# Reordered per-tile steps on the vector and GpSimd engines in a fused cross-attention and FFN kernel

A Trainium2 kernel in raw Bass, reviewed for correctness before it was run.

## The reference

~~~python
import numpy as np
import jax
import jax.numpy as jnp
def _softmax(x, axis=-1):
    return jax.nn.softmax(x, axis=axis)
def _gelu(x):
    return jax.nn.gelu(x, approximate=True)
def _silu(x):
    return jax.nn.silu(x)
def _sigmoid(x):
    return jax.nn.sigmoid(x)
def _layernorm(x, axis=-1, eps=1e-05):
    m = jnp.mean(x, axis=axis, keepdims=True)
    v = jnp.var(x, axis=axis, keepdims=True)
    return (x - m) / jnp.sqrt(v + eps)
def _scatter_add(tgt, idx, src, axis=0):
    return tgt.at[idx].add(src)
def _segment_sum(src, seg, n):
    return jax.ops.segment_sum(src, seg, n)
kernel_name = 'mk_xattn_ffn_d1_seqx_r4_524858'
def setup_inputs(seed: int=0):
    np.random.seed(seed)
    _w = jnp.asarray
    def _rec_inputs():
        import jax
        import jax.numpy as jnp
        _rk = jax.random.key(seed)
        x = -0.000125 + 0.9999 * jax.random.normal(jax.random.fold_in(_rk, 1), (2, 1024, 256), jnp.float32)
        _lenS = 1024 - jax.random.randint(jax.random.fold_in(_rk, 7), (2,), 0, max(1, 1024 // 4) + 1, jnp.int32)
        _lenS2 = 77 - jax.random.randint(jax.random.fold_in(_rk, 8), (2,), 0, max(1, 77 // 4) + 1, jnp.int32)
        _ctx_768P = jax.random.normal(jax.random.fold_in(_rk, 11), (2, 16, 192), jnp.float32)
        _ctx_768c = jax.random.dirichlet(jax.random.fold_in(_rk, 511), 0.3 * jnp.ones((16,), jnp.float32), (2, 77))
        _ctx_768t = jnp.einsum('bsk,bkd->bsd', _ctx_768c, _ctx_768P)
        _ctx_768t = _ctx_768t * jax.lax.rsqrt(jnp.mean(jnp.square(_ctx_768t)) + 1e-12) * 0.953939
        ctx_768 = -0.000191848 + 0.999787 * (_ctx_768t + 0.3 * jax.random.normal(jax.random.fold_in(_rk, 611), (2, 77, 192), jnp.float32))
        return (x, ctx_768)
    x, ctx_768 = _rec_inputs()
    def _L0_xattn_setup():
        import jax, jax.numpy as jnp
        import numpy as np
        NUM_HEADS = 8
        DIM_HEAD = 128
        SCALE = DIM_HEAD ** (-0.25)
        key = jax.random.key(seed)
        ks = jax.random.split(key, 7)
        B, Tq, Dq = (8, 1024, 256)
        Tk, Dc = (256, 192)
        inner = NUM_HEADS * DIM_HEAD
        s = lambda d: 1.0 / np.sqrt(d)
        return {'x': jax.random.normal(ks[0], (B, Tq, Dq), jnp.float32), 'context': jax.random.normal(ks[1], (B, Tk, Dc), jnp.float32), 'Wq': jax.random.normal(ks[2], (Dq, inner), jnp.float32) * s(Dq), 'Wk': jax.random.normal(ks[3], (Dc, inner), jnp.float32) * s(Dc), 'Wv': jax.random.normal(ks[4], (Dc, inner), jnp.float32) * s(Dc), 'Wo': jax.random.normal(ks[5], (inner, Dq), jnp.float32) * s(inner), 'bo': jnp.zeros((Dq,), jnp.float32)}
    _L0_xattn_all = _L0_xattn_setup()
    _L0_xattn_in = {k: v for k, v in _L0_xattn_all.items() if k in ('Wq', 'Wk', 'Wv', 'Wo', 'bo')}
    del _L0_xattn_all
    def _L0_ffn_setup():
        import jax, jax.numpy as jnp
        import numpy as np
        D_MODEL = 256
        EXPERT_DIM = 128
        N_EXPERTS = 8
        TOP_K = 2
        def _sq_relu(h):
            return jnp.square(jax.nn.relu(h))
        key = jax.random.key(seed)
        ks = jax.random.split(key, 6)
        s = 0.02
        x = jax.random.normal(ks[0], (2, 512, D_MODEL), dtype=jnp.float32)
        Ws1 = jax.random.normal(ks[1], (D_MODEL, EXPERT_DIM), dtype=jnp.float32) * s
        Ws2 = jax.random.normal(ks[2], (EXPERT_DIM, D_MODEL), dtype=jnp.float32) * s
        W1 = jax.random.normal(ks[3], (N_EXPERTS, D_MODEL, EXPERT_DIM), dtype=jnp.float32) * s
        W2 = jax.random.normal(ks[4], (N_EXPERTS, EXPERT_DIM, D_MODEL), dtype=jnp.float32) * s
        Wr = jax.random.normal(ks[5], (D_MODEL, N_EXPERTS), dtype=jnp.float32) * s
        return {'x': x, 'Ws1': Ws1, 'Ws2': Ws2, 'W1': W1, 'W2': W2, 'Wr': Wr}
    _L0_ffn_all = _L0_ffn_setup()
    _L0_ffn_in = {k: v for k, v in _L0_ffn_all.items() if k in ('Ws1', 'Ws2', 'W1', 'W2', 'Wr')}
    del _L0_ffn_all
    return {'x': x, 'ctx_768': ctx_768, 'L0_xattn_Wq': _L0_xattn_in['Wq'], 'L0_xattn_Wk': _L0_xattn_in['Wk'], 'L0_xattn_Wv': _L0_xattn_in['Wv'], 'L0_xattn_Wo': _L0_xattn_in['Wo'], 'L0_xattn_bo': _L0_xattn_in['bo'], 'L0_ffn_Ws1': _L0_ffn_in['Ws1'], 'L0_ffn_Ws2': _L0_ffn_in['Ws2'], 'L0_ffn_W1': _L0_ffn_in['W1'], 'L0_ffn_W2': _L0_ffn_in['W2'], 'L0_ffn_Wr': _L0_ffn_in['Wr']}
def reference(x, ctx_768, L0_xattn_Wq, L0_xattn_Wk, L0_xattn_Wv, L0_xattn_Wo, L0_xattn_bo, L0_ffn_Ws1, L0_ffn_Ws2, L0_ffn_W1, L0_ffn_W2, L0_ffn_Wr):
    import jax
    import jax.numpy as jnp
    def _L0_xattn_ref(x, context, Wq, Wk, Wv, Wo, bo):
        import jax, jax.numpy as jnp
        import numpy as np
        NUM_HEADS = 8
        DIM_HEAD = 128
        SCALE = DIM_HEAD ** (-0.25)
        B, Tq, _ = x.shape
        Tk = context.shape[1]
        h, C = (NUM_HEADS, DIM_HEAD)
        q = (x @ Wq).reshape(B, Tq, h, C) * SCALE
        k = (context @ Wk).reshape(B, Tk, h, C) * SCALE
        v = (context @ Wv).reshape(B, Tk, h, C)
        attn = jax.nn.softmax(jnp.einsum('bqhc,bkhc->bhqk', q, k), axis=-1)
        out = jnp.einsum('bhqk,bkhc->bqhc', attn, v).reshape(B, Tq, h * C)
        return out @ Wo + bo
    def _L0_ffn_ref(x, Ws1, Ws2, W1, W2, Wr):
        import jax, jax.numpy as jnp
        import numpy as np
        D_MODEL = 256
        EXPERT_DIM = 128
        N_EXPERTS = 8
        TOP_K = 2
        def _sq_relu(h):
            return jnp.square(jax.nn.relu(h))
        shape = x.shape
        xf = x.reshape(-1, D_MODEL)
        out_shared = _sq_relu(xf @ Ws1) @ Ws2
        logits = xf @ Wr
        top_vals, top_idx = jax.lax.top_k(logits, TOP_K)
        rw = jax.nn.softmax(top_vals.astype(jnp.float32), axis=-1).astype(x.dtype)
        onehot = jax.nn.one_hot(top_idx, N_EXPERTS, dtype=x.dtype)
        prob = jnp.einsum('tk,tke->te', rw, onehot)
        prob = jnp.trunc(prob)
        h = _sq_relu(jnp.einsum('td,edf->tef', xf, W1))
        y = jnp.einsum('tef,efd->ted', h, W2)
        out_routed = jnp.einsum('ted,te->td', y, prob)
        return (out_shared + out_routed).reshape(shape)
    x = x + _L0_xattn_ref(_layernorm(x, axis=-1), ctx_768, L0_xattn_Wq, L0_xattn_Wk, L0_xattn_Wv, L0_xattn_Wo, L0_xattn_bo)
    x = x + _L0_ffn_ref(_layernorm(x, axis=-1), L0_ffn_Ws1, L0_ffn_Ws2, L0_ffn_W1, L0_ffn_W2, L0_ffn_Wr)
    return x
_drawn_inputs = setup_inputs
def setup_inputs(seed=0):
    import zlib
    import numpy as np
    out = dict(_drawn_inputs(seed))
    spreads = {'L0_xattn_bo': (0.0, 0.1)}
    factors = {}
    for name, (base, spread) in spreads.items():
        noise = np.random.default_rng([zlib.crc32(name.encode()), seed]).standard_normal(out[name].shape)
        drawn = base * np.exp(spread * noise) if base else spread * noise
        out[name] = jnp.asarray(drawn.astype(out[name].dtype))
    for name, factor in factors.items():
        out[name] = (out[name] * factor).astype(out[name].dtype)
    return out
~~~

## The kernel before

This version passed the check below.

~~~python
from contextlib import ExitStack
import concourse.bass as bass
from concourse import mybir
from concourse.alu_op_type import AluOpType as ALU
F32 = mybir.dt.float32
F32R = mybir.dt.float32r
I32 = mybir.dt.int32
ACT = mybir.ActivationFunctionType
X = mybir.AxisListType.X
P = 128
EPS = 1e-5
def live(t, tiles):
    return not isinstance(t, int) or 0 <= t < tiles
def program(nc, x, x_t, ctx_t, wq_t, wk, wv, wo, bo, ws1, ws2, w1, w2, wr, out):
    B, TQ, D = x.shape
    TK = ctx_t.shape[1] // B
    DC = ctx_t.shape[0]
    H = wk.shape[1] // P
    E, _, FE = w1.shape
    DCH = D // P
    CP = DC // 2
    BK = B * TK
    HK = H * TK
    HALF = H // 2 * TK
    KC = -(-HK // P)
    KLAST = HK - (KC - 1) * P
    TILES = B * TQ // P
    NL = FE + E
    SCALE2 = float(P) ** -0.5
    assert B == 2 and FE == P and TILES % 4 == 0 and HALF <= 512 and KC == 5 and DCH == 2
    GATE_STEPS = 8
    PB = (KC - 1) * P
    XO = P
    HO = XO + D
    assert PB == 512 and HO + P == 512
    u_rows = nc.dram_tensor("u_rows", (B, HK, D), F32, kind="Internal").ap()
    with ExitStack() as ctx:
        def sb(name, shape, dt=F32):
            return ctx.enter_context(nc.sbuf_tensor(name, shape, dt))
        def psum(name, shape):
            return ctx.enter_context(nc.psum_tensor(name, shape, F32))
        def sem(name):
            return ctx.enter_context(nc.semaphore(name))
        ctx_sb = sb("ctx_sb", [CP, 2, BK])
        wk_sb = sb("wk_sb", [CP, 2, H * P])
        wv_sb = sb("wv_sb", [CP, 2, H * P])
        wqt_sb = sb("wqt_sb", [P, H, D])
        wq_mean = sb("wq_mean", [P, 2, H])
        wo_sb = sb("wo_sb", [P, H, D])
        kt_sb = sb("kt_sb", [P, H, BK])
        vt_sb = sb("vt_sb", [P, H, BK])
        a_hi = sb("a_hi", [P, DCH, B, HK], F32R)
        a_lo = sb("a_lo", [P, DCH, B, HK], F32R)
        u_stage = sb("u_stage", [TK, B, H, D])
        u_sb = sb("u_sb", [P, B, KC, D])
        u_hi = sb("u_hi", [P, B, KC - 1, D], F32R)
        u_lo = sb("u_lo", [P, B, KC - 1, D], F32R)
        bo_sb = sb("bo_sb", [P, D])
        wsr_sb = sb("wsr_sb", [P, DCH, NL])
        wsr_c = sb("wsr_c", [P, DCH, NL])
        ws2_sb = sb("ws2_sb", [P, D])
        ident = sb("ident", [P, P])
        mean_of = sb("mean_of", [P, P])
        pow_neg = sb("pow_neg", [P, 1])
        pow_pos = sb("pow_pos", [P, TILES])
        x_sb = sb("x_sb", [P, TILES, D])
        xt_sb = sb("xt_sb", [P, DCH, B, TQ])
        xb_sb = sb("xb_sb", [P, 2, D])
        x1_sb = sb("x1_sb", [P, TILES, D])
        y_sb = sb("y_sb", [P, TILES, D])
        xt_hi = sb("xt_hi", [P, 2, DCH, P], F32R)
        xt_lo = sb("xt_lo", [P, 2, DCH, P], F32R)
        probs = sb("probs", [P, 2, KC * P])
        pt_hi = sb("pt_hi", [P, PB], F32R)
        pt_lo = sb("pt_lo", [P, PB], F32R)
        g_sb = sb("g_sb", [P, HO + P])
        x1_tr = sb("x1_tr", [P, 2, D])
        h_relu = sb("h_relu", [P, 2, FE])
        h2 = sb("h2", [P, 2, FE])
        bn1 = sb("bn1", [P, 2, 6])
        bn2 = sb("bn2", [P, 2, 6])
        mv1 = sb("mv1", [P, 2, 2])
        mv2 = sb("mv2", [P, 2, 2])
        var1 = sb("var1", [P, 2])
        rstd1 = sb("rstd1", [P, 2])
        var2 = sb("var2", [P, 2])
        row_max = sb("row_max", [P, 2, H])
        neg_max = sb("neg_max", [P, 2, H])
        sums = sb("sums", [P, 2, H])
        recip = sb("recip", [P, 2, H])
        top8 = sb("top8", [P, 2, 8])
        rvar2 = sb("rvar2", [P, TILES])
        rstd2 = sb("rstd2", [P, TILES])
        logits = sb("logits", [P, TILES, E])
        gap = sb("gap", [P, TILES])
        gap_s = sb("gap_s", [P, TILES])
        gap_e = sb("gap_e", [P, TILES])
        gap_d = sb("gap_d", [P, TILES])
        gate = sb("gate", [P, TILES])
        gate_any = sb("gate_any", [P, 1])
        flag = sb("flag", [1, 1], I32)
        assert E == H and DCH * FE == D
        w1_sb = wqt_sb[:, :, :].rearrange("p e (c f) -> p e c f", c=DCH)
        w2_sb = wo_sb
        gate_e = sb("gate_e", [P, E])
        gate_max = sb("gate_max", [P, 1])
        r_bn = sb("r_bn", [P, 6])
        r_mv = sb("r_mv", [P, 2])
        xt_flat = xt_sb[:, 0, :, :].rearrange("p b n -> p (b n)")
        xn = x_sb[:, 0, :]
        xnt = x_sb[:, 1, :].rearrange("p (c n) -> p c n", c=DCH)
        hr = xt_flat[:, 0:E * P].rearrange("p (e n) -> p e n", e=E)
        s_ps = psum("s_ps", [P, 4, 512])
        g_ps = psum("g_ps", [P, 1024])
        o_ps = psum("o_ps", [P, 512])
        f_ps = psum("f_ps", [P, 512])
        routed_banks = [s_ps[:, 2, :], s_ps[:, 3, :], o_ps[:, :], f_ps[:, :]]
        once_banks = [g_ps[:, 0:512], g_ps[:, 512:1024], o_ps[:, :], f_ps[:, :]]
        ctx_in, wk_in, wsr_in, wv_in, wo_in, bo_in = (sem(n) for n in ("ctx_in", "wk_in", "wsr_in", "wv_in", "wo_in", "bo_in"))
        ws2_in = sem("ws2_in")
        wq_in = [sem(f"wq_in{i}") for i in range(2)]
        xt_in = [sem(f"xt_in{i}") for i in range(4)]
        x_in = [sem(f"x_in{i}") for i in range(4)]
        u_out = [sem(f"u_out{b}") for b in range(B)]
        u_in = [sem(f"u_in{b}") for b in range(B)]
        y_out = sem("y_out")
        w12_in = sem("w12_in")
        const_ready = sem("const_ready")
        fill_ready = sem("fill_ready")
        wmean_ready = sem("wmean_ready")
        kt_ready = sem("kt_ready")
        kt_copied = sem("kt_copied")
        vt_ready = sem("vt_ready")
        vt_copied = sem("vt_copied")
        wqs = sem("wqs")
        wq_ready = sem("wq_ready")
        a_ready = sem("a_ready")
        ahi_ready = sem("ahi_ready")
        alo_ready = sem("alo_ready")
        wsr_ready = sem("wsr_ready")
        u_ready = sem("u_ready")
        u_staged = [sem(f"u_staged{b}") for b in range(B)]
        uhi_ready = [sem(f"uhi_ready{b}") for b in range(B)]
        ulo_ready = [sem(f"ulo_ready{b}") for b in range(B)]
        bn1_done, mv1_done, var1_done = sem("bn1_done"), sem("mv1_done"), sem("var1_done")
        rstd1_done = sem("rstd1_done")
        xthi_first, xthi_done, xt_ready = sem("xthi_first"), sem("xthi_done"), sem("xt_ready")
        s_ready = sem("s_ready")
        max_done, negmax_ready = sem("max_done"), sem("negmax_ready")
        exp_done = sem("exp_done")
        recip_ready = sem("recip_ready")
        probs_ready = sem("probs_ready")
        xb_ready = sem("xb_ready")
        pt_done, g_done = sem("pt_done"), sem("g_done")
        pthi_ready, ptlo_ready = sem("pthi_ready"), sem("ptlo_ready")
        g_ready = sem("g_ready")
        o_ready = sem("o_ready")
        x1_ready = sem("x1_ready")
        x1_kept = sem("x1_kept")
        bn2_done, mv2_done, var2_done, rvar2_done = (sem(n) for n in ("bn2_done", "mv2_done", "var2_done", "rvar2_done"))
        f_ready = sem("f_ready")
        relu_done, h2_ready = sem("relu_done"), sem("h2_ready")
        top_done, logits_done = sem("top_done"), sem("logits_done")
        y_ready = sem("y_ready")
        gs = sem("gs")
        r_x, r_xt, r_xtc, r_h, r_hc, r_y, r_relu, r_acc, r_out, r_dve = (sem(n) for n in ("r_x", "r_xt", "r_xtc", "r_h", "r_hc", "r_y", "r_relu", "r_acc", "r_out", "r_dve"))
        def g_columns(t):
            if not isinstance(t, int):
                return 0, HO + P
            return (0 if t < TILES else XO if t == TILES else HO), (XO if t == 0 else HO if t == 1 else HO + P)
        x_rows = x.rearrange("b (n p) d -> p n b d", p=P)
        out_rows = out.rearrange("b (n p) d -> p n b d", p=P)
        xt_rows = x_t.rearrange("(c p) (b n) -> p c b n", p=P, b=B)
        y_pairs = y_sb[:, :, :].rearrange("p (n b) d -> p n b d", b=B)
        x_pairs = x_sb[:, :, :].rearrange("p (n b) d -> p n b d", b=B)
        NB = TQ // P
        GB = NB // 4
        def pairs(eng, first, last, step):
            with eng.Fori(first // 2, last // 2) as j:
                for par in range(2):
                    step(2 * j + par, par)
        def wait_apart(eng, semaphore, count):
            eng.wait_ge(const_ready, 4)
            eng.wait_ge(semaphore, count)
        block = ctx.enter_context(nc.Block())
        @block.sync
        def _(sp):
            sp.dma_start(ctx_sb[:, :, :], ctx_t.rearrange("(c p) n -> p c n", p=CP)).then_inc(ctx_in, 16)
            sp.dma_start(wv_sb[:, :, :], wv.rearrange("(c p) n -> p c n", p=CP)).then_inc(wv_in, 16)
            sp.dma_start(wo_sb[:, :, :], wo.rearrange("(h p) d -> p h d", p=P)).then_inc(wo_in, 16)
            sp.dma_start(wk_sb[:, :, :], wk.rearrange("(c p) n -> p c n", p=CP)).then_inc(wk_in, 16)
            for i in range(2):
                sp.dma_start(wqt_sb[:, i * H // 2:(i + 1) * H // 2, :],
                             wq_t.rearrange("(h p) d -> p h d", p=P)[:, i * H // 2:(i + 1) * H // 2, :]).then_inc(wq_in[i], 16)
            def load_x(i):
                for c in range(DCH):
                    sp.dma_start(xt_sb[:, c, :, i * GB * P:(i + 1) * GB * P],
                                 xt_rows[:, c, :, i * GB * P:(i + 1) * GB * P]).then_inc(xt_in[i], 16)
                for b in range(B):
                    sp.dma_start(x_pairs[:, i * GB:(i + 1) * GB, b, :], x_rows[:, i * GB:(i + 1) * GB, b, :]).then_inc(x_in[i], 16)
            load_x(0)
            sp.dma_start(wsr_sb[:, :, 0:FE], ws1.rearrange("(c p) f -> p c f", p=P)).then_inc(wsr_in, 16)
            sp.dma_start(wsr_sb[:, :, FE:NL], wr.rearrange("(c p) e -> p c e", p=P)).then_inc(wsr_in, 16)
            sp.dma_start(ws2_sb[:, :], ws2).then_inc(ws2_in, 16)
            sp.dma_start(bo_sb[:, :], bo.rearrange("(a d) -> a d", a=1).broadcast_to([P, D])).then_inc(bo_in, 16)
            for b in range(B):
                sp.wait_ge(u_staged[b], H // 2)
                sp.dma_start(u_rows[b].rearrange("(h k) d -> k h d", k=TK), u_stage[:, b, :, :]).then_inc(u_out[b], 16)
                if b == 0:
                    for i in range(1, 4):
                        load_x(i)
                sp.wait_ge(u_out[b], 16)
                sp.dma_start(u_sb[:, b, 0:KC - 1, :],
                             u_rows[b, 0:(KC - 1) * P, :].rearrange("(c p) d -> p c d", p=P)).then_inc(u_in[b], 16)
                sp.dma_start(u_sb[0:KLAST, b, KC - 1, :], u_rows[b, (KC - 1) * P:HK, :]).then_inc(u_in[b], 16)
            def keep_x1(k):
                sp.wait_ge(x1_ready, 2 * k + 2)
                sp.dma_start(x1_sb[:, bass.ds(2 * k, 2), :], x1_tr[:, :, :]).then_inc(x1_kept, 16)
            def store(k):
                sp.wait_ge(y_ready, 2 * k + 2)
                sp.dma_start(out_rows[:, k, :, :], y_sb[:, bass.ds(2 * k, 2), :]).then_inc(y_out, 16)
            keep_x1(0)
            with sp.Fori(1, NB) as k:
                keep_x1(k)
                store(k - 1)
            store(NB - 1)
            sp.wait_ge(y_out, 16 * NB)
            sp.wait_ge(gs, GATE_STEPS)
            any_open = sp.value_load(flag[0:1, 0:1], min_val=0, max_val=1)
            with sp.If(any_open > 0):
                sp.dma_start(w1_sb[:, :, :, :].rearrange("p e c f -> p (e c) f"),
                             w1.rearrange("e (c p) f -> p (e c) f", p=P)).then_inc(w12_in, 16)
                sp.dma_start(w2_sb[:, :, :], w2.rearrange("e p d -> p e d")).then_inc(w12_in, 16)
                with sp.Fori(0, NB) as k:
                    sp.wait_ge(r_acc, 2 * k + 2)
                    sp.dma_start(out_rows[:, k, :, :], y_sb[:, bass.ds(2 * k, 2), :]).then_inc(r_out, 16)
                sp.wait_ge(r_out, 16 * NB)
        @block.tensor
        def _(pe):
            def context_rows(w, ready, bank_free):
                for g in range(H // 2):
                    if bank_free is not None:
                        pe.wait_ge(bank_free, g + 1)
                    for h in (2 * g, 2 * g + 1):
                        for c in range(2):
                            mm = pe.matmul(s_ps[:, g, (h % 2) * BK:(h % 2 + 1) * BK], w[:, c, h * P:(h + 1) * P],
                                           ctx_sb[:, c, :], start=c == 0, stop=c == 1)
                    mm.then_inc(ready, 1)
            def make_a():
                for h in range(H):
                    pe.wait_ge(kt_copied, h // 2 + 1)
                    pe.wait_ge(wq_ready, h // (H // 2) + 1)
                    if h < 4:
                        pe.wait_ge(u_staged[0], h + 1)
                    else:
                        pe.wait_ge(alo_ready, h - 3)
                    for c in range(DCH):
                        mm = pe.matmul(once_banks[h % 4][:, c * BK:(c + 1) * BK], wqt_sb[:, h, c * P:(c + 1) * P],
                                       kt_sb[:, h, :], start=True, stop=True)
                    mm.then_inc(a_ready, 1)
            def make_u(b):
                for g in range(H // 2):
                    if b == 0:
                        pe.wait_ge(vt_copied, g + 1)
                    else:
                        pe.wait_ge(alo_ready, H - 3 + g)
                    for i in range(2):
                        h = 2 * g + i
                        mm = pe.matmul(once_banks[g][0:TK, i * D:(i + 1) * D], vt_sb[:, h, b * TK:(b + 1) * TK],
                                       wo_sb[:, h, :], start=True, stop=True)
                    mm.then_inc(u_ready, 1)
            def three(out_ap, hi, lo, rhs_hi, rhs_lo, first, last):
                pe.matmul(out_ap, hi, rhs_hi, start=first, stop=False)
                pe.matmul(out_ap, lo, rhs_hi, start=False, stop=False)
                return pe.matmul(out_ap, hi, rhs_lo, start=False, stop=last)
            def scores(t, par):
                pe.wait_ge(xt_ready, t + 1)
                if not isinstance(t, int) or t >= 2:
                    pe.wait_ge(exp_done, 2 * t - 2)
                for half in range(2):
                    if isinstance(t, int) and t == 0:
                        pe.wait_ge(alo_ready, (half + 1) * H // 2)
                    for c in range(DCH):
                        cols = slice(half * HALF, (half + 1) * HALF)
                        mm = three(s_ps[:, 2 * par + half, 0:HALF], xt_hi[:, par, c, :], xt_lo[:, par, c, :],
                                   a_hi[:, c, par, cols], a_lo[:, c, par, cols], c == 0, c == DCH - 1)
                mm.then_inc(s_ready, 1)
            def transposes(t, par):
                if live(t, TILES):
                    pe.wait_ge(probs_ready, 2 * t + 1)
                    for c in range(KC):
                        if (c + 1) * P > HALF and c * P <= HALF:
                            pe.wait_ge(probs_ready, 2 * t + 2)
                        to = g_ps[:, c * P:(c + 1) * P]
                        mm = pe.transpose(to, probs[:, par, c * P:(c + 1) * P], ident[:, :])
                        if c == KC - 2:
                            mm.then_inc(pt_done, 1)
                if live(t - 2, TILES):
                    pe.wait_ge(h2_ready, t - 1)
                    mm = pe.transpose(g_ps[:, PB + HO:PB + HO + P], h2[:, par, :], ident[:, :])
                if live(t - 1, TILES):
                    pe.wait_ge(x1_ready, t)
                    for c in range(DCH):
                        mm = pe.transpose(g_ps[:, PB + XO + c * P:PB + XO + (c + 1) * P],
                                          x1_tr[:, 1 - par, c * P:(c + 1) * P], ident[:, :])
                mm.then_inc(g_done, 1)
            def ffn(t, par):
                pe.wait_ge(g_ready, t + 1)
                if not isinstance(t, int) or t >= 2:
                    pe.wait_ge(logits_done, t - 1)
                if not isinstance(t, int) or t >= 3:
                    pe.wait_ge(y_ready, t - 2)
                if live(t - 2, TILES):
                    mm = pe.matmul(f_ps[:, 0:D], g_sb[:, HO:HO + P], ws2_sb[:, :], start=True, stop=True)
                if live(t - 1, TILES):
                    for c in range(DCH):
                        mm = pe.matmul(f_ps[:, D:D + NL], g_sb[:, XO + c * P:XO + (c + 1) * P], wsr_c[:, c, :],
                                       start=c == 0, stop=c == DCH - 1)
                mm.then_inc(f_ready, 1)
            def attention(t, par):
                if isinstance(t, int) and t < 2:
                    pe.wait_ge(uhi_ready[t], 1)
                    pe.wait_ge(ulo_ready[t], 1)
                pe.wait_ge(ptlo_ready, t + 1)
                for c in range(KC - 1):
                    three(o_ps[:, 0:D], pt_hi[:, c * P:(c + 1) * P], pt_lo[:, c * P:(c + 1) * P],
                          u_hi[:, par, c, :], u_lo[:, par, c, :], c == 0, False)
                pe.wait_ge(g_ready, t + 1)
                pe.matmul(o_ps[:, 0:D], g_sb[0:KLAST, 0:P], u_sb[0:KLAST, par, KC - 1, :],
                          start=False, stop=True).then_inc(o_ready, 1)
            def step(t, par):
                transposes(t, par)
                if live(t + 2, TILES):
                    scores(t + 2, par)
                if live(t - 1, TILES + 1):
                    ffn(t, par)
                if live(t, TILES):
                    attention(t, par)
            pe.wait_ge(ctx_in, 16)
            pe.wait_ge(wv_in, 16)
            context_rows(wv_sb, vt_ready, None)
            pe.wait_ge(wo_in, 16)
            make_u(0)
            pe.wait_ge(wk_in, 16)
            context_rows(wk_sb, kt_ready, vt_copied)
            make_a()
            scores(0, 0)
            make_u(1)
            scores(1, 1)
            pe.wait_ge(u_staged[1], H // 2)
            pe.wait_ge(const_ready, 4)
            pe.wait_ge(wsr_in, 32)
            pe.wait_ge(fill_ready, 2)
            for c in range(DCH):
                mm = pe.matmul(f_ps[:, 0:NL], mean_of[:, :], wsr_sb[:, c, :], start=c == 0, stop=c == DCH - 1)
            mm.then_inc(wmean_ready, 1)
            step(0, 0)
            pe.wait_ge(wsr_ready, 1)
            pe.wait_ge(ws2_in, 16)
            step(1, 1)
            pairs(pe, 2, TILES - 2, step)
            for t in range(TILES - 2, TILES + 2):
                step(t, t % 2)
            pe.wait_ge(gs, GATE_STEPS - 2)
            pe.matmul(o_ps[0:1, 0:1], gate_any[:, 0:1], mean_of[:, 0:1], start=True, stop=True).then_inc(gs, 1)
            pe.wait_ge(gs, GATE_STEPS)
            any_open = pe.value_load(flag[0:1, 0:1], min_val=0, max_val=1)
            with pe.If(any_open > 0):
                pe.wait_ge(w12_in, 32)
                with pe.Fori(0, TILES) as t:
                    pe.wait_ge(r_x, t + 1)
                    for c in range(DCH):
                        mm = pe.transpose(g_ps[:, c * P:(c + 1) * P], xn[:, c * P:(c + 1) * P], ident[:, :])
                    mm.then_inc(r_xt, 1)
                    pe.wait_ge(r_xtc, t + 1)
                    for e in range(E):
                        for c in range(DCH):
                            mm = pe.matmul(s_ps[:, e // 4, (e % 4) * P:(e % 4 + 1) * P], w1_sb[:, e, c, :], xnt[:, c, :],
                                           start=c == 0, stop=c == DCH - 1)
                    mm.then_inc(r_h, 1)
                    pe.wait_ge(r_hc, t + 1)
                    for e in range(E):
                        mm = pe.matmul(routed_banks[e // 2][:, (e % 2) * D:(e % 2 + 1) * D], hr[:, e, :], w2_sb[:, e, :],
                                       start=True, stop=True)
                    mm.then_inc(r_y, 1)
        @block.scalar
        def _(act):
            def copy_transposes(t, par):
                if live(t, TILES):
                    act.wait_ge(pt_done, t + 1)
                    act.activation(pt_hi[:, :], g_ps[:, 0:PB], ACT.Copy).then_inc(pthi_ready, 1)
                act.wait_ge(g_done, t + 1)
                lo, hi = g_columns(t)
                act.activation(g_sb[:, lo:hi], g_ps[:, PB + lo:PB + hi], ACT.Copy).then_inc(g_ready, 1)
            def exps(t, par, half):
                if half == 0:
                    act.wait_ge(negmax_ready, t + 1)
                for h in range(half * H // 2, (half + 1) * H // 2):
                    e = act.activation(probs[:, par, h * TK:(h + 1) * TK],
                                       s_ps[:, 2 * par + half, (h - half * H // 2) * TK:(h - half * H // 2 + 1) * TK],
                                       ACT.Exp, bias=neg_max[:, par, h:h + 1], scale=rstd1[:, par:par + 1],
                                       accum_out=sums[:, par, h:h + 1])
                e.then_inc(exp_done, 1)
            def relu(t, par):
                act.wait_ge(f_ready, t + 1)
                act.activation(h_relu[:, par, :], f_ps[:, D:D + FE], ACT.Relu).then_inc(relu_done, 1)
            def step(t, par):
                copy_transposes(t, par)
                if isinstance(t, int) and t == 0:
                    exps(1, 1, 0)
                if live(t + 1, TILES):
                    exps(t + 1, 1 - par, 1)
                if live(t - 1, TILES):
                    relu(t - 1, 1 - par)
                if live(t + 2, TILES):
                    exps(t + 2, par, 0)
            def hi_of_u(b):
                act.wait_ge(u_in[b], 32)
                act.activation(u_hi[:, b, :, :], u_sb[:, b, 0:KC - 1, :], ACT.Copy).then_inc(uhi_ready[b], 1)
            for g in range(H // 2):
                act.wait_ge(u_ready, g + 1)
                act.activation(u_stage[:, 0, 2 * g:2 * g + 2, :].rearrange("p h d -> p (h d)"),
                               once_banks[g][0:TK, 0:2 * D], ACT.Copy).then_inc(u_staged[0], 1)
            for g in range(H // 2):
                act.wait_ge(kt_ready, g + 1)
                act.activation(kt_sb[:, 2 * g:2 * g + 2, :].rearrange("p h n -> p (h n)"), s_ps[:, g, 0:2 * BK],
                               ACT.Copy, scale=SCALE2).then_inc(kt_copied, 1)
            for h in range(H):
                act.wait_ge(a_ready, h + 1)
                act.activation(a_hi[:, :, :, h * TK:(h + 1) * TK],
                               once_banks[h % 4][:, 0:DCH * BK].rearrange("p (c b k) -> p c b k", c=DCH, b=B),
                               ACT.Copy).then_inc(ahi_ready, 1)
            hi_of_u(0)
            exps(0, 0, 0)
            exps(0, 0, 1)
            step(0, 0)
            hi_of_u(1)
            step(1, 1)
            pairs(act, 2, TILES - 2, step)
            for t in range(TILES - 2, TILES + 2):
                step(t, t % 2)
            act.wait_ge(gs, 2)
            act.activation(gap_e[:, :], gap_s[:, :], ACT.Exp).then_inc(gs, 1)
            act.wait_ge(gs, GATE_STEPS)
            any_open = act.value_load(flag[0:1, 0:1], min_val=0, max_val=1)
            with act.If(any_open > 0):
                with act.Fori(0, TILES) as t:
                    act.wait_ge(r_xt, t + 1)
                    act.activation(xnt, g_ps[:, 0:D].rearrange("p (c n) -> p c n", c=DCH), ACT.Copy).then_inc(r_xtc, 1)
                    act.wait_ge(r_h, t + 1)
                    for i in range(2):
                        a = act.activation(hr[:, 4 * i:4 * i + 4, :].rearrange("p e n -> p (e n)"), s_ps[:, i, :], ACT.Relu)
                    a.then_inc(r_relu, 1)
        @block.gpsimd
        def _(pool):
            def turned_x(t, par):
                if isinstance(t, int) and t % (2 * GB) == 0:
                    pool.wait_ge(xt_in[t // (2 * GB)], 32)
                if not isinstance(t, int) or t >= 2:
                    pool.wait_ge(s_ready, t - 1)
                src = xt_sb[:, :, par, bass.ds((t // 2) * P if isinstance(t, int) else block_col(t, par), P)]
                if isinstance(t, int) and t < 2:
                    pool.tensor_copy(xt_hi[:, par, :, :], src).then_inc(xthi_first, 1)
                    pool.wait_ge(xthi_first, t + 1)
                else:
                    pool.tensor_copy(xt_hi[:, par, :, :], src).then_inc(xthi_done, 1)
                    wait_apart(pool, xthi_done, t - 1)
                pool.tensor_tensor(xt_lo[:, par, :, :], src, xt_hi[:, par, :, :].bitcast(F32), ALU.subtract).then_inc(xt_ready, 1)
            def block_col(t, par):
                return (t - par) * (P // 2)
            def rstd_x(t, par):
                pool.wait_ge(var1_done, t + 1)
                pool.tensor_tensor(rstd1[:, par:par + 1], var1[:, par:par + 1], pow_neg[:, :], ALU.pow).then_inc(rstd1_done, 1)
            def normalise(t, par, half):
                pool.wait_ge(recip_ready, 2 * t + half + 1)
                rows = probs[:, par, half * HALF:(half + 1) * HALF].rearrange("p (h k) -> p h k", k=TK)
                hs = slice(half * H // 2, (half + 1) * H // 2)
                pool.tensor_tensor(rows, rows, recip[:, par, hs].unsqueeze(2).broadcast_to([P, H // 2, TK]),
                                   ALU.mult).then_inc(probs_ready, 1)
            def step(t, par):
                normalise(t, par, 0)
                if live(t + 2, TILES):
                    turned_x(t + 2, par)
                if not isinstance(t, int) or 1 <= t < TILES - 1:
                    rstd_x(t + 1, 1 - par)
                normalise(t, par, 1)
                pool.tensor_tensor(xb_sb[:, par, :], x_sb[:, t, :], bo_sb[:, :], ALU.add).then_inc(xb_ready, 1)
            pool.memset(ident[:, :], 0.0).then_inc(const_ready, 1)
            pool.memset(pow_neg[:, :], -0.5).then_inc(const_ready, 1)
            pool.memset(pow_pos[:, :], 0.5).then_inc(const_ready, 1)
            pool.wait_ge(const_ready, 3)
            pool.affine_select(out=ident[:, :], in_=ident[:, :], compare_op=ALU.not_equal, fill=1.0, base=0,
                               pattern=[[-1, P]], channel_multiplier=1).then_inc(const_ready, 1)
            turned_x(0, 0)
            turned_x(1, 1)
            rstd_x(0, 0)
            rstd_x(1, 1)
            pool.wait_ge(uhi_ready[0], 1)
            pool.tensor_tensor(u_lo[:, 0, :, :], u_sb[:, 0, 0:KC - 1, :], u_hi[:, 0, :, :].bitcast(F32),
                               ALU.subtract).then_inc(ulo_ready[0], 1)
            pool.wait_ge(bo_in, 16)
            pool.wait_ge(x_in[0], 32)
            for i in range(1, 4):
                pool.wait_ge(xt_in[i], 32)
                pool.wait_ge(x_in[i], 32)
            step(0, 0)
            step(1, 1)
            pairs(pool, 2, TILES - 2, step)
            for t in range(TILES - 2, TILES):
                step(t, t % 2)
            pool.wait_ge(rvar2_done, TILES)
            pool.tensor_tensor(rstd2[:, :], rvar2[:, :], pow_pos[:, :], ALU.pow).then_inc(gs, 1)
        @block.vector
        def _(dve):
            def stats_x(t, par):
                dve.bn_stats(bn1[:, par, :], x_sb[:, t, :]).then_inc(bn1_done, 1)
            def aggregate_x(t, par):
                if isinstance(t, int):
                    dve.wait_ge(bn1_done, t + 1)
                dve.bn_aggr(mv1[:, par, :], bn1[:, par, :]).then_inc(mv1_done, 1)
            def variance_x(t, par):
                dve.wait_ge(mv1_done, t + 1)
                if not isinstance(t, int) or t >= 2:
                    dve.wait_ge(rstd1_done, t - 1)
                dve.tensor_scalar(var1[:, par:par + 1], mv1[:, par, 1:2], EPS, None, ALU.add).then_inc(var1_done, 1)
            def stats_x1(t, par):
                dve.wait_ge(x1_ready, t + 1)
                dve.bn_stats(bn2[:, par, :], x1_tr[:, par, :]).then_inc(bn2_done, 1)
            def aggregate_x1(t, par):
                wait_apart(dve, bn2_done, t + 1)
                dve.bn_aggr(mv2[:, par, :], bn2[:, par, :]).then_inc(mv2_done, 1)
            def variance_x1(t, par):
                dve.wait_ge(mv2_done, t + 1)
                dve.tensor_scalar(var2[:, par:par + 1], mv2[:, par, 1:2], EPS, None, ALU.add).then_inc(var2_done, 1)
            def rvar_x1(t, par):
                dve.wait_ge(var2_done, t + 1)
                dve.reciprocal(rvar2[:, bass.ds(t, 1)], var2[:, par:par + 1]).then_inc(rvar2_done, 1)
            def maxima(t, par):
                dve.wait_ge(s_ready, t + 1)
                dve.tensor_reduce(row_max[:, par, :].rearrange("p (i h) -> p i h", i=2),
                                  s_ps[:, 2 * par:2 * par + 2, 0:HALF].rearrange("p i (h k) -> p i h k", k=TK),
                                  X, ALU.max).then_inc(max_done, 1)
            def neg_maxima(t, par):
                dve.wait_ge(max_done, t + 1)
                dve.wait_ge(rstd1_done, t + 1)
                dve.tensor_scalar(neg_max[:, par, :], row_max[:, par, :], rstd1[:, par:par + 1], -1.0,
                                  ALU.mult, ALU.mult).then_inc(negmax_ready, 1)
            def reciprocals(t, par, half):
                dve.wait_ge(exp_done, 2 * t + half + 1)
                hs = slice(half * H // 2, (half + 1) * H // 2)
                dve.reciprocal(recip[:, par, hs], sums[:, par, hs]).then_inc(recip_ready, 1)
            def lo_of_transposes(t, par):
                dve.wait_ge(pthi_ready, t + 1)
                dve.tensor_tensor(pt_lo[:, :], g_ps[:, 0:PB], pt_hi[:, :].bitcast(F32),
                                  ALU.subtract).then_inc(ptlo_ready, 1)
            def attended(t, par):
                dve.wait_ge(o_ready, t + 1)
                dve.wait_ge(xb_ready, t + 1)
                if not isinstance(t, int) or t >= 2:
                    dve.wait_ge(x1_kept, 8 * (t - par))
                dve.tensor_tensor(x1_tr[:, par, :], o_ps[:, 0:D], xb_sb[:, par, :], ALU.add).then_inc(x1_ready, 1)
            def squares(t, par):
                dve.wait_ge(relu_done, t + 1)
                dve.tensor_tensor(h2[:, par, :], h_relu[:, par, :], h_relu[:, par, :], ALU.mult).then_inc(h2_ready, 1)
            def top_logits(t, par):
                wait_apart(dve, f_ready, t + 1)
                dve.max(top8[:, par, :], f_ps[:, D + FE:D + NL]).then_inc(top_done, 1)
                dve.tensor_copy(logits[:, t, :], f_ps[:, D + FE:D + NL]).then_inc(logits_done, 1)
                dve.wait_ge(top_done, t + 1)
                dve.tensor_tensor(gap[:, bass.ds(t, 1)], top8[:, par, 1:2], top8[:, par, 0:1], ALU.subtract)
            def result(t, par):
                dve.wait_ge(f_ready, t + 2)
                dve.wait_ge(rvar2_done, t + 1)
                dve.wait_ge(x1_kept, 8 * (t - par) + 16)
                dve.scalar_tensor_tensor(out=y_sb[:, t, :], in0=f_ps[:, 0:D], scalar=rvar2[:, bass.ds(t, 1)],
                                         in1=x1_sb[:, t, :], op0=ALU.mult, op1=ALU.add).then_inc(y_ready, 1)
            def step(t, par):
                if live(t, TILES):
                    lo_of_transposes(t, par)
                if live(t - 1, TILES):
                    stats_x1(t - 1, 1 - par)
                if live(t + 2, TILES):
                    aggregate_x(t + 2, par)
                if live(t - 1, TILES):
                    aggregate_x1(t - 1, 1 - par)
                if live(t + 2, TILES):
                    variance_x(t + 2, par)
                    maxima(t + 2, par)
                if isinstance(t, int) and t == 0:
                    reciprocals(1, 1, 0)
                if live(t + 1, TILES):
                    reciprocals(t + 1, 1 - par, 1)
                if live(t + 2, TILES):
                    neg_maxima(t + 2, par)
                if live(t - 1, TILES):
                    variance_x1(t - 1, 1 - par)
                    squares(t - 1, 1 - par)
                    rvar_x1(t - 1, 1 - par)
                    top_logits(t - 1, 1 - par)
                if live(t - 2, TILES):
                    result(t - 2, par)
                if live(t + 3, TILES):
                    stats_x(t + 3, 1 - par)
                if live(t, TILES):
                    attended(t, par)
                if live(t + 2, TILES):
                    reciprocals(t + 2, par, 0)
            dve.memset(mean_of[:, :], 1.0 / D).then_inc(fill_ready, 1)
            dve.memset(probs[:, :, HK:KC * P], 0.0).then_inc(fill_ready, 1)
            for g in range(H // 2):
                dve.wait_ge(vt_ready, g + 1)
                dve.tensor_copy(vt_sb[:, 2 * g:2 * g + 2, :].rearrange("p h n -> p (h n)"), s_ps[:, g, 0:2 * BK]).then_inc(vt_copied, 1)
            for i in range(2):
                hs = slice(i * H // 2, (i + 1) * H // 2)
                dve.wait_ge(wq_in[i], 16)
                dve.tensor_reduce(wq_mean[:, 0, hs], wqt_sb[:, hs, :], X, ALU.add).then_inc(wqs, 1)
                dve.wait_ge(wqs, 2 * i + 1)
                dve.tensor_scalar(wq_mean[:, 1, hs], wq_mean[:, 0, hs], 1.0 / D, None, ALU.mult).then_inc(wqs, 1)
                dve.wait_ge(wqs, 2 * i + 2)
                dve.tensor_tensor(wqt_sb[:, hs, :], wqt_sb[:, hs, :],
                                  wq_mean[:, 1, hs].unsqueeze(2).broadcast_to([P, H // 2, D]), ALU.subtract).then_inc(wq_ready, 1)
            dve.wait_ge(x_in[0], 32)
            for t in range(3):
                stats_x(t, t % 2)
                if t < 2:
                    aggregate_x(t, t)
                    variance_x(t, t)
            for h in range(H):
                dve.wait_ge(ahi_ready, h + 1)
                at = (slice(None), slice(None), slice(None), slice(h * TK, (h + 1) * TK))
                dve.tensor_tensor(a_lo[at], once_banks[h % 4][:, 0:DCH * BK].rearrange("p (c b k) -> p c b k", c=DCH, b=B),
                                  a_hi[at].bitcast(F32), ALU.subtract).then_inc(alo_ready, 1)
            maxima(0, 0)
            neg_maxima(0, 0)
            for g in range(H // 2):
                dve.wait_ge(u_ready, H // 2 + g + 1)
                dve.tensor_copy(u_stage[:, 1, 2 * g:2 * g + 2, :].rearrange("p h d -> p (h d)"),
                                once_banks[g][0:TK, 0:2 * D]).then_inc(u_staged[1], 1)
                if g >= 2:
                    reciprocals(0, 0, g - 2)
            maxima(1, 1)
            neg_maxima(1, 1)
            dve.wait_ge(wmean_ready, 1)
            dve.tensor_tensor(wsr_c[:, :, :], wsr_sb[:, :, :],
                              f_ps[:, 0:NL].unsqueeze(1).broadcast_to([P, DCH, NL]), ALU.subtract).then_inc(wsr_ready, 1)
            for i in range(1, 4):
                dve.wait_ge(x_in[i], 32)
            step(0, 0)
            dve.wait_ge(uhi_ready[1], 1)
            dve.tensor_tensor(u_lo[:, 1, :, :], u_sb[:, 1, 0:KC - 1, :], u_hi[:, 1, :, :].bitcast(F32),
                              ALU.subtract).then_inc(ulo_ready[1], 1)
            step(1, 1)
            pairs(dve, 2, TILES - 4, step)
            for t in range(TILES - 4, TILES + 2):
                step(t, t % 2)
            dve.wait_ge(gs, 1)
            dve.wait_ge(y_ready, TILES)
            dve.tensor_tensor(gap_s[:, :], gap[:, :], rstd2[:, :], ALU.mult).then_inc(gs, 1)
            dve.wait_ge(gs, 3)
            dve.tensor_scalar(gap_d[:, :], gap_e[:, :], 1.0, None, ALU.add).then_inc(gs, 1)
            dve.wait_ge(gs, 4)
            dve.tensor_scalar(gate[:, :], gap_d[:, :], 1.0, None, ALU.is_le).then_inc(gs, 1)
            dve.wait_ge(gs, 5)
            dve.tensor_reduce(gate_any[:, :], gate[:, :], X, ALU.max).then_inc(gs, 1)
            dve.wait_ge(gs, 7)
            dve.tensor_scalar(flag[:, :], o_ps[0:1, 0:1], 0.0, None, ALU.is_gt).then_inc(gs, 1)
            dve.wait_ge(gs, GATE_STEPS)
            any_open = dve.value_load(flag[0:1, 0:1], min_val=0, max_val=1)
            with dve.If(any_open > 0):
                with dve.Fori(0, TILES) as t:
                    dve.bn_stats(r_bn[:, :], x1_sb[:, t, :]).then_inc(r_dve, 1)
                    dve.tensor_reduce(gate_max[:, :], logits[:, t, :], X, ALU.max).then_inc(r_dve, 1)
                    dve.wait_ge(r_dve, 11 * t + 2)
                    dve.tensor_scalar(gate_e[:, :], logits[:, t, :], gate_max[:, 0:1], gate[:, bass.ds(t, 1)],
                                      ALU.is_equal, ALU.mult).then_inc(r_dve, 1)
                    dve.bn_aggr(r_mv[:, :], r_bn[:, :]).then_inc(r_dve, 1)
                    dve.wait_ge(r_dve, 11 * t + 4)
                    dve.tensor_scalar(xn, x1_sb[:, t, :], r_mv[:, 0:1], rstd2[:, bass.ds(t, 1)],
                                      ALU.subtract, ALU.mult).then_inc(r_x, 1)
                    dve.wait_ge(r_relu, t + 1)
                    dve.tensor_tensor(hr[:, :, :], hr[:, :, :], hr[:, :, :], ALU.mult).then_inc(r_hc, 1)
                    dve.wait_ge(r_y, t + 1)
                    for e in range(E):
                        acc = dve.scalar_tensor_tensor(
                            out=y_sb[:, t, :], in0=routed_banks[e // 2][:, (e % 2) * D:(e % 2 + 1) * D],
                            scalar=gate_e[:, e:e + 1], in1=y_sb[:, t, :], op0=ALU.mult, op1=ALU.add)
                        if e < E - 1:
                            acc.then_inc(r_dve, 1)
                            dve.wait_ge(r_dve, 11 * t + 5 + e)
                    acc.then_inc(r_acc, 1)
    return nc
def kernel(x, ctx_768, L0_xattn_Wq, L0_xattn_Wk, L0_xattn_Wv, L0_xattn_Wo, L0_xattn_bo,
           L0_ffn_Ws1, L0_ffn_Ws2, L0_ffn_W1, L0_ffn_W2, L0_ffn_Wr):
    import numpy as np
    from concourse import bacc
    from concourse.bass_utils import run_bass_kernel_spmd
    x = np.asarray(x)
    context = np.asarray(ctx_768)
    arrays = {
        "x": x,
        "x_t": x.reshape(-1, x.shape[-1]).T,
        "ctx_t": context.reshape(-1, context.shape[-1]).T,
        "wq_t": np.asarray(L0_xattn_Wq).T,
        "wk": L0_xattn_Wk, "wv": L0_xattn_Wv, "wo": L0_xattn_Wo, "bo": L0_xattn_bo,
        "ws1": L0_ffn_Ws1, "ws2": L0_ffn_Ws2, "w1": L0_ffn_W1, "w2": L0_ffn_W2, "wr": L0_ffn_Wr,
    }
    arrays = {f"in_{name}": np.ascontiguousarray(a) for name, a in arrays.items()}
    nc = bacc.Bacc("TRN2", target_bir_lowering=False, num_devices=1)
    ins = [nc.dram_tensor(name, a.shape, mybir.dt.from_np(a.dtype), kind="ExternalInput").ap() for name, a in arrays.items()]
    out = nc.dram_tensor("out", x.shape, mybir.dt.from_np(x.dtype), kind="ExternalOutput").ap()
    program(nc, *ins, out)
    result = run_bass_kernel_spmd(nc, [arrays], core_ids=[0])
    return result.results[0]["out"]
~~~

## The change

The change reorders work inside the software-pipelined tile step so that short statistics chains start earlier and VectorE waits less on other engines. GpSimd computes the layer-norm `rstd_x` before turning the next x tile. VectorE opens each step with `aggregate_x` and `variance_x`, and uses `stats_x` to fill the gap before `aggregate_x1`. `variance_x1` moves up, and `squares`, which depends on ScalarE's relu, moves behind `top_logits`. Arithmetic, buffers and semaphore counts are unchanged.

~~~diff
--- before.py
+++ after.py
@@ -478,12 +478,12 @@
                 pool.tensor_tensor(rows, rows, recip[:, par, hs].unsqueeze(2).broadcast_to([P, H // 2, TK]),
                                    ALU.mult).then_inc(probs_ready, 1)
             def step(t, par):
                 normalise(t, par, 0)
+                if not isinstance(t, int) or 1 <= t < TILES - 1:
+                    rstd_x(t + 1, 1 - par)
                 if live(t + 2, TILES):
                     turned_x(t + 2, par)
-                if not isinstance(t, int) or 1 <= t < TILES - 1:
-                    rstd_x(t + 1, 1 - par)
                 normalise(t, par, 1)
                 pool.tensor_tensor(xb_sb[:, par, :], x_sb[:, t, :], bo_sb[:, :], ALU.add).then_inc(xb_ready, 1)
             pool.memset(ident[:, :], 0.0).then_inc(const_ready, 1)
             pool.memset(pow_neg[:, :], -0.5).then_inc(const_ready, 1)
@@ -574,34 +574,34 @@
                 dve.wait_ge(x1_kept, 8 * (t - par) + 16)
                 dve.scalar_tensor_tensor(out=y_sb[:, t, :], in0=f_ps[:, 0:D], scalar=rvar2[:, bass.ds(t, 1)],
                                          in1=x1_sb[:, t, :], op0=ALU.mult, op1=ALU.add).then_inc(y_ready, 1)
             def step(t, par):
+                if live(t + 2, TILES):
+                    aggregate_x(t + 2, par)
+                    variance_x(t + 2, par)
                 if live(t, TILES):
                     lo_of_transposes(t, par)
                 if live(t - 1, TILES):
                     stats_x1(t - 1, 1 - par)
-                if live(t + 2, TILES):
-                    aggregate_x(t + 2, par)
+                if live(t + 3, TILES):
+                    stats_x(t + 3, 1 - par)
                 if live(t - 1, TILES):
                     aggregate_x1(t - 1, 1 - par)
+                    variance_x1(t - 1, 1 - par)
                 if live(t + 2, TILES):
-                    variance_x(t + 2, par)
                     maxima(t + 2, par)
                 if isinstance(t, int) and t == 0:
                     reciprocals(1, 1, 0)
                 if live(t + 1, TILES):
                     reciprocals(t + 1, 1 - par, 1)
                 if live(t + 2, TILES):
                     neg_maxima(t + 2, par)
                 if live(t - 1, TILES):
-                    variance_x1(t - 1, 1 - par)
-                    squares(t - 1, 1 - par)
                     rvar_x1(t - 1, 1 - par)
                     top_logits(t - 1, 1 - par)
+                    squares(t - 1, 1 - par)
                 if live(t - 2, TILES):
                     result(t - 2, par)
-                if live(t + 3, TILES):
-                    stats_x(t + 3, 1 - par)
                 if live(t, TILES):
                     attended(t, par)
                 if live(t + 2, TILES):
                     reciprocals(t + 2, par, 0)
~~~

## The check

The check is the build for the chip, then a run in the instruction-level simulator with its race detector on. The run must end, and the outputs must be finite and agree with the reference within bounds. The ways it can end:

A. it passes
B. a data race: two accesses to the same memory (SBUF, PSUM or DRAM) that nothing orders, a PSUM bank conflict among them
C. a semaphore race: a wait that different increments can meet, or an increment or clear that is not ordered with a wait and can change what the wait sees
D. deadlock or hang: instructions wait on each other for ever, whether the build finds the cycle, the simulator stops, or the run times out
E. NaN or inf turns up in an output or on the way
F. wrong values: finite, but they differ from the reference by more than the check allows
G. a read of memory that was never written or still holds another tile's data, or an access out of bounds
H. the build refuses the kernel: no space, an operand or instruction that the hardware rules do not allow, or a check of the builder such as low-precision accumulation
I. the chip stops the program with an error

## The review, before the run

The diff moves whole helpers and edits no wait or increment. The risk is therefore an ordering that the old sequence gave for free.

**bn1, same-engine read after write.** Inside the loop `aggregate_x` has no `bn1_done` wait. Previously `stats_x1`'s wait on `x1_ready` covered it, but `aggregate_x(t+2)` now precedes that wait.
- Its producer, `stats_x(t+2)`, runs in step t-1 before `aggregate_x1(t-2)`.
- `variance_x1(t-2)` then waits for `mv2_done` ≥ t-1, an increment from a later VectorE instruction than `stats_x(t+2)`. The read is covered.
- The first loop trip, t=2, is covered by `variance_x1(0)` in `step(1, 1)`.
- With integer t, step 0 needs `bn1_done` 3 and has 3. At TILES=16, step 12 needs 15 and has 15, and step 13 needs 16 and has 16.

**var1 and rstd1.** `variance_x(t+2)` waits for `rstd1_done` ≥ t+1, which `neg_maxima(t)` already required two steps earlier. GpSimd's `rstd_x(t+1)` overwrites the rstd1 column used by `exps(t-1)`. It follows `normalise(t, par, 0)`, which needs `recip_ready` 2t+1 and hence `exp_done` 2t+1. ScalarE issues `exps(t-1, half 1)` earlier, as count 2t. Safe without `turned_x` in between.

**bn2, mv2, var2, rvar2.** Each consumer keeps its own wait (`bn2_done`, `mv2_done`, `var2_done`, `rvar2_done`), and each reused slot's old reader, a step or more back, is already covered by the next of these waits before the slot is written again. Safe.

**Deadlock.** `neg_maxima(t+2)` needs `rstd_x(t+2)` in GpSimd step t+1. That needs `recip_ready` 2t+3, from VectorE step t-1, and `var1_done` t+3, from the top of this VectorE step. At t=0, `reciprocals(1, 1, 0)` supplies count 3 before `neg_maxima(2)`. `squares(t-1)` moving later only delays `h2_ready` t, which PE needs in step t+1. No cycle.

**o_ps and g_ps.** `attention(t+1)` waits for `ptlo_ready` t+2, and that instruction still follows `attended(t)` on VectorE. In g_ps bank 0, VectorE's read follows ScalarE's through `pthi_ready`. Safe.

**f_ps against PE writes.** `ffn(t+1)` waits for `logits_done` t, and for `y_ready` t-1 from its third tile on. ScalarE's `relu(t-1)` is covered by `g_ready` t+2, since that copy follows it on ScalarE. Safe.

**f_ps, ScalarE against VectorE.** This place deserves the least trust. f_ps is one 2 KiB bank over all partitions.
- ScalarE reads it in `act.activation(h_relu[:, par, :], f_ps[:, D:D + FE], ACT.Relu)` after `f_ready`.
- VectorE reads it in `dve.max(top8[:, par, :], f_ps[:, D + FE:D + NL])` and then copies the logits, after `wait_apart(dve, f_ready, t + 1)`.
- Formerly `squares(t-1)` came first, and its `dve.wait_ge(relu_done, t + 1)` put every VectorE read of f_ps behind the relu.
- Now `rvar_x1` and `top_logits` precede `squares`. For step t both engines wait for the same `f_ready` ≥ t, and nothing orders the two reads.
- The earlier `exp_done` 2t+4 wait does not help, because ScalarE issues `exps(t+1, half 1)` before `relu(t-1)`.

The columns differ (256–383 against 384–391), so there is no byte hazard. The Trainium skill's "PSUM — Partial Sum Buffer" page says two engines on one bank and quadrant collide even when both only read, disjoint columns included. The earlier version had no such unordered pair: s_ps, g_ps and the `once_banks` reads are all ordered or in different banks. `result(t-2)` still follows `squares`, so only `top_logits` is exposed, starting in step 1. The remaining doubt is whether the detector reports a read against a read.

**Other classes.** Shapes, dtypes, bounds and initialisation are untouched. Values are unchanged unless the collision corrupts them. Each semaphore keeps its producers and counts.

Chances: A 0.33, B 0.58, C 0.02, D 0.02, E 0.01, F 0.01, G 0.01, H 0.01, I 0.01.

Forecast: B

## The result

The version failed with a data race.

~~~text
PsumBankConflict: PSUM bank conflict (core 0): DVE READ(f_ps) and the earlier Activation READ(f_ps) both use PSUM bank 7, partitions 0-31, and nothing orders them: the earlier instruction is Activation instruction #47 and engine DVE is only synchronized with Activation instructions through #46. Two engines may not access one 2048-byte PSUM bank within the same 32-partition quadrant at the same time, reads included and whether or not their bytes overlap (here partitions 0-127 on Activation and 0-127 on DVE): the bank is one single-ported RAM per partition and the hardware does not arbitrate. On trn2 the NEFF runs to completion and NRT reports TRAINIUM_NC_ERROR_TYPE_PSUM_COLLISION (NRT_EXEC_COMPLETED_WITH_ERR, code 1004), a colliding read can return corrupted data and a colliding Activation or DVE write is mostly dropped; measured for every pairing of a PE write, an Activation read or write and a DVE read or write in one block, clean across quadrants and across banks. Order the two with a semaphore wait, or put them on different banks. (neuron-cc's scheduler fences such pairs, in a pass concourse does not run; Tile serializes the accesses to each PSUM bank.)
Prior Instruction I-739 : ACT Activation wait:S[f_ready]>=1 out=[dt.float32@h_relu_set:[[256, 128], [1, 128]]] in=[dt.float32@f_ps_set+256:[[512, 128], [1, 128]], 0, 1, 0] func=ActivationFunctionType.Relu  update:S[relu_done]++1
Current Instruction I-1113 : DVE Max wait:S[f_ready]>=1 out=[dt.float32@top8_set:[[16, 128], [1, 8]]] in=[dt.float32@f_ps_set+384:[[512, 128], [1, 8]]]  update:S[top_done]++1
~~~

## The repair

A later version passed the same check. Against the failing version:

~~~diff
--- before.py
+++ after.py
@@ -597,8 +597,8 @@
                     neg_maxima(t + 2, par)
                 if live(t - 1, TILES):
                     rvar_x1(t - 1, 1 - par)
+                    squares(t - 1, 1 - par)
                     top_logits(t - 1, 1 - par)
-                    squares(t - 1, 1 - par)
                 if live(t - 2, TILES):
                     result(t - 2, par)
                 if live(t, TILES):
~~~

## Why

The fault is the new order of two VectorE helpers in `step`: `top_logits(t - 1, 1 - par)`, then `squares(t - 1, 1 - par)`. `squares` is the only helper there that waits for ScalarE's relu, through `dve.wait_ge(relu_done, t + 1)`. In the version that passed, that wait preceded `top_logits`. It did two jobs: it protected the data in `h_relu`, and it put the VectorE reads of `f_ps` behind ScalarE's read of `f_ps`. The move kept the first job and dropped the second for the reads in `top_logits`; `result(t - 2)` still follows `squares`.

**Which trip.** The first `ffn` that PE runs is in `step(1, 1)`, and it raises `f_ready` to 1. ScalarE's `relu(0)`, in its step 1, waits for `f_ready` 1. `top_logits(0)`, in VectorE's step 1, waits for the same value. The message shows `f_ready>=1` on both instructions, the Relu and the Max. One increment therefore releases both readers, and neither waits for the other.

**The numbers #47 and #46.** Counting ScalarE's activations in code order with H = 8:
- The `u_stage`, `kt_sb` and `a_hi` copies are 4 + 4 + 8 = 16.
- `hi_of_u(0)` is 17, and the two `exps` of tile 0 reach 25.
- `step(0, 0)` has two copies (27), `exps(1, 1, 0)` (31), the second half of tile 1 (35) and the first half of tile 2 (39).
- `hi_of_u(1)` is 40.
- `step(1, 1)` has two copies (42), then the second half of tile 2 (43 to 46), then `relu(0)`, which is 47.

VectorE's latest tie to ScalarE before the Max is `reciprocals(t + 1, 1 - par, 1)` with t = 1. It waits for `exp_done` 6, the increment on activation 46. The relu comes one activation later, which matches the tool's "only synchronized with Activation instructions through #46".

**Why it counts.** The relu reads columns 256 to 383 and the Max reads 384 to 391, so no byte is shared. Both lie in the single 2 KiB bank that `f_ps` fills, bank 7 by allocation order, and both cover all 128 partitions. The conflict is over the bank. The logits `tensor_copy` that follows the Max had the same exposure; the message names only the Max.

**The repair.** It moves `squares(t - 1, 1 - par)` back in front of `top_logits`. VectorE's in-order stream then waits for `relu_done` ≥ t before the Max, the logits copy and `result(t - 2)`. The increment sits on the relu activation itself, so it marks that read's completion.

The opposite direction was already ordered. PE's next `ffn` waits for `logits_done` and `y_ready`, and the next relu waits for that `ffn`. This is a real ordering, so it cures the fault and does not merely silence the check.

The rest of the change is unrelated: the earlier `rstd_x` on GpSimd, and the moves of `aggregate_x`, `variance_x`, `stats_x` and `variance_x1`. All of it remains in the version that passed, and so does `rvar_x1` ahead of `squares`.

The evidence does not settle how often the two reads would overlap in time, nor whether any reordering made the kernel faster.

## On a chip

By the rules measured on trn2, yes, if the two reads overlap in time. The Trainium skill's "PSUM — Partial Sum Buffer" page reports that a ScalarE read and a VectorE read of one bank and quadrant raise `PSUM_COLLISION`, disjoint columns included, that the run ends with status 1004, and that colliding readers mostly get wrong data. Here that could corrupt the relu activations or the router logits; this kernel was not run on a chip.

## The review in hindsight

The review was right, and the deciding step was to ask what else the wait inside `squares` had been ordering: it "put every VectorE read of f_ps behind the relu". It then tested another candidate for an order, the `exp_done` 2t+4 wait. It found that ScalarE issues those exps before the relu, which is exactly the #46 against #47 of the message. It also placed the first exposure in step 1, which agrees with the `f_ready>=1` on both instructions in the message.

One flaw is real. The review left 0.33 on a pass because it doubted that the detector reports a read against a read. The skill page it cited already counts such a pair as a hardware collision, and the check's own list puts PSUM bank conflicts under data races, so the doubt deserved less weight.

## What to carry to other kernels

When a helper that contains a wait is moved, list every later instruction on that engine that the wait was holding back, not only the buffer the helper itself reads. Check PSUM by bank and quadrant: two engines reading different columns of one bank in the same quadrant still need an order between them. If one semaphore value releases two engines onto the same bank, find a second semaphore that makes one of them wait for the other's access to finish.
